# Equivariant graph message passing with segment softmax attention over edges

A Trainium2 kernel in raw Bass, and a series of changes to it. Each change is traced through the code, then its result is given.

The kernel runs as a chain of stages, `prep`, `nodes0`, `edges0`, `nodes1`, `edges1`, `softmax`, `edges2` and `nodes2`, which pass node tables and edge messages through DRAM and keep the attention logits in SBUF. In `edges1` each of 784 steps handles 256 edges: `layer1` on VectorE forms products in `prod1`, TensorE transposes them into `xp`, ScalarE copies them to `pt1`, and `stage1` multiplies them into `op` in PSUM. ScalarE's `sigmoids` and VectorE's `layer2` then read `op`, and ScalarE's `scalar_terms` and `layer2` build `prod2`, which is transposed in the same way and multiplied into `hp` for the message that is stored. The engines run ahead of one another by a few steps, so the loops are entered after a prologue. Counting semaphores that start at `START` = 16 order them, and a wait for `START` plus a step number names the step it needs.

## The inputs

The reference program's inputs, by name, type and shape:

~~~text
x: float32 [12500, 160]
src: int32 [200000]
dst: int32 [200000]
edge_attr_16: float32 [200000, 16]
edge_attr_4: float32 [200000, 4]
node_vec1: float32 [12500, 1]
L0_gnn_Wfc1: float32 [16, 64]
L0_gnn_Wfc2: float32 [64, 192]
L0_gnn_Wsc0: float32 [64, 64]
L0_gnn_Wsc1: float32 [32, 32]
L0_gnn_Wl1_0: float32 [64, 64]
L0_gnn_Wl1_1: float32 [32, 32]
L0_gnn_Wl2_s: float32 [96, 64]
L0_gnn_Wl2_v: float32 [96, 32]
L0_gnn_Wa: float32 [96, 1]
L1_gnn_gamma_s: float32 [64]
L1_gnn_beta_s: float32 [64]
L1_gnn_gamma_v: float32 [32]
L1_gnn_Ws_src: float32 [64, 64]
L1_gnn_Wv_src: float32 [32, 32]
L1_gnn_Ws_dst: float32 [64, 64]
L1_gnn_Wv_dst: float32 [32, 32]
L1_gnn_W_rbf: float32 [16, 224]
L1_gnn_W_alpha: float32 [96, 64]
L1_gnn_alpha_dot: float32 [1, 4, 16]
L1_gnn_Ws_val: float32 [96, 64]
L1_gnn_Wv_val: float32 [128, 32]
L1_gnn_Wg: float32 [64, 32]
L1_gnn_w2_ss: float32 [64]
L1_gnn_w2_sv: float32 [64]
L1_gnn_w2_vs: float32 [32]
L1_gnn_w2_vv0: float32 [32]
L1_gnn_w2_vv1: float32 [32]
L1_gnn_Ws_vlin: float32 [96, 64]
L1_gnn_Wv_vlin: float32 [128, 32]
L1_gnn_Wps: float32 [64, 64]
L1_gnn_Wpv: float32 [32, 32]
~~~

## The kernel

This version passes the check below. Parts that the changes do not touch are left out, as marked.

~~~python
import concourse.bass as bass
from concourse import mybir
from contextlib import ExitStack
import numpy as np
P = 128
N, E = 12500, 200000
CS, CV = 64, 32
D = CS + 3 * CV
DX = CS + 5 * CV
FC, WN0, WN1 = 16, 192, 224
HEADS, AS, AV = 4, 16, 8
HW = AS + 3 * AV
K = 4
NP = 784
NT = 2 * NP
NI = NP // K
NPL = NP + K
NC = 13
NTC = NC * P
NB = 49
NN = NB * 2 * P
T0W = 4 * 96 + 2
T0I = T0W - 1
HR = HEADS * (HW + 1)
SKIP = 16384
BIG = 1.0e30
START = 16
META = 16
EPS = 1e-5
F32 = mybir.dt.float32
I32 = mybir.dt.int32
ALU = mybir.AluOpType
ACT = mybir.ActivationFunctionType
AX = mybir.AxisListType
W_COLS = {}
def wait_alone(eng, sem, value):
    if not isinstance(value, int):
        value = eng.snap(eng.to_reg(value))
    eng.wait_ge(sem, 0)
    eng.wait_ge(sem, value)
class Steps:
    def __init__(self, eng, sem):
        self.eng, self.sem, self.n, self.base = eng, sem, 0, 0
    def did(self, ins):
        ins.then_inc(self.sem, 1)
        self.n += 1
        return self.n
    def after(self, n):
        self.eng.wait_ge(self.sem, self.base + n)
    def after_alone(self, n):
        wait_alone(self.eng, self.sem, self.base + n)
    def link(self, ins):
        self.after(self.did(ins))
def build(nc, x, attr, meta, dstp, esT, wpack, wconst, out):
    top = ExitStack()
    dram = lambda name, shape, dt=F32: nc.dram_tensor(name, shape, dt).ap()
    F = dram("F_table", [NN, D])
    T0 = dram("T0_table", [NN, T0W])
    A = dram("A_table", [NN, DX])
    B = dram("B_table", [NN, DX])
    X1 = dram("X1_nodes", [NN, D])
    H = dram("H_messages", [NP, P, 2 * HR])
    T1 = dram("T1_table", [NN, HR])
    with top:
        sb = lambda name, shape, dt=F32: top.enter_context(nc.sbuf_tensor(name, shape, dt))
# ... lines 66 to 72 left out
        attr_s = sb("attr_s", [P, 2 * NB])
        w1v = sb("w1v", [P, CV])
        w1s = sb("w1s", [96, 160])
        w2v = sb("w2v", [P, CV])
        w2s = sb("w2s", [96, CS])
# ... lines 78 to 83 left out
        W = lambda name: wt[:W_COLS[name][1], W_COLS[name][0]:W_COLS[name][0] + W_COLS[name][2]]
        C = lambda j: wc[:, j:j + 1]
# ... lines 86 to 93 left out
class Stage:
    def __init__(self, nc, name):
        self.nc, self.name, self.stack = nc, name, ExitStack()
# ... lines 97 to 100 left out
    def sb(self, name, shape, dt=F32):
        return self.stack.enter_context(self.nc.sbuf_tensor(f"{self.name}_{name}", shape, dt))
    def ps(self, name, shape, dt=F32):
        return self.stack.enter_context(self.nc.psum_tensor(f"{self.name}_{name}", shape, dt))
    def sem(self, name):
        return self.stack.enter_context(self.nc.semaphore(f"{self.name}_{name}"))
def prep(nc, v):
    wt, wc, ident, iota, tabs, logit = v["wt"], v["wc"], v["ident"], v["iota"], v["tabs"], v["logit"]
    W, C = v["W"], v["C"]
    w1v, w1s, w2v, w2s = v["w1v"], v["w1s"], v["w2v"], v["w2s"]
    dstp = v["dstp"]
    with Stage(nc, "prep") as st:
# ... lines 113 to 122 left out
        single = st.sb("single", [P, NC])
        tp = st.ps("tp", [P, 2, 512])
        gp = st.ps("gp", [96, CV])
        loaded, made, built = st.sem("loaded"), st.sem("made"), st.sem("built")
        turned, kept, cleared, step = st.sem("turned"), st.sem("kept"), st.sem("cleared"), st.sem("step")
# ... lines 128 to 131 left out
        with nc.Block() as block:
            @block.sync
            def _(sp):
                sp.dma_start(wt[:, :], v["wpack"]).then_inc(loaded, 16)
                sp.dma_start(wc[:, :], v["wconst"]).then_inc(loaded, 16)
                sp.dma_start(v["attr_s"][:, :], v["attr"]).then_inc(loaded, 16)
                for k, s in enumerate(shifts):
                    src = dstp[P + 1 + s:P + 1 + s + NTC * P].rearrange("(c p e) -> p c e", p=P, e=P)
                    sp.dma_start(ints[k], src).then_inc(loaded, 16)
                sp.wait_ge(zeroed, 1)
                n = 0
                for table, width in ((T0, T0W), (T1, HR)):
                    flat = table.rearrange("n w -> (n w)").rearrange("(q p w) -> q p w", p=P, w=width)
                    for q in range(2 * NB):
                        sp.dma_start(flat[q], zero[:, :width]).then_inc(cleared, 16)
                        n += 16
                sp.wait_ge(cleared, n)
            @block.gpsimd
            def _(pool):
                nc.gpsimd.memset(ident[:, :], 0.0).then_inc(made, 1)
                nc.gpsimd.iota(iota[:, :], [[1, P]], base=0, channel_multiplier=0,
                               allow_small_or_imprecise_dtypes=True).then_inc(made, 1)
                pool.wait_ge(made, 2)
                nc.gpsimd.affine_select(out=ident[:, :], in_=ident[:, :], compare_op=ALU.not_equal, fill=1.0,
                                        base=0, pattern=[[-1, P]], channel_multiplier=1).then_inc(made, 1)
            @block.vector
            def _(dve):
                V = nc.vector
# ... lines 160 to 166 left out
                s.link(V.tensor_scalar(W("l2s"), W("l2s"), wc[:96, 0:1], None, ALU.mult))
                s.link(V.tensor_scalar(w1v[:, :], W("wv_val"), C(1), None, ALU.mult))
                s.link(V.tensor_scalar(w1s[:, :128], W("w1s"), wc[:96, 2:3], None, ALU.mult))
                s.link(V.tensor_scalar(w2v[:, :], W("wv_vlin"), C(1), W("w2_v"), ALU.mult, ALU.mult))
                s.link(V.tensor_scalar(w2s[:, :], W("ws_vlin"), wc[:96, 2:3], W("w2_s"), ALU.mult, ALU.mult))
# ... lines 172 to 204 left out
            def _(pe):
                pe.wait_ge(loaded, 16 * 8)
                nc.tensor.matmul(gp[:, :], W("ws_valT"), W("wg"), start=True, stop=True).then_inc(gates, 1)
                pe.wait_ge(made, 3)
                pe.wait_ge(built, 1)
                for b, batch in enumerate(batches):
                    if b >= 2:
                        pe.wait_ge(kept, b - 1)
                    for q, (k, c) in enumerate(batch):
                        last = nc.tensor.transpose(tp[:, b % 2, q * P:(q + 1) * P], byt[:, k, c], ident[:, :])
                    last.then_inc(turned, 1)
            @block.scalar
            def _(act):
                flat = tabs[:, :, :].rearrange("p k t -> p (k t)")
                for b, batch in enumerate(batches):
                    act.wait_ge(turned, b + 1)
                    w = len(batch) * P
                    nc.scalar.activation(flat[:, b * 512:b * 512 + w], tp[:, b % 2, :w], ACT.Copy).then_inc(kept, 1)
                act.wait_ge(kept, len(batches))
def nodes0(nc, v):
# ... lines 225 to 227 left out
    with Stage(nc, "nodes0") as st:
# ... lines 229 to 234 left out
        with nc.Block() as block:
            @block.sync
            def _(sp):
                with sp.Fori(0, NB) as b:
                    sp.wait_ge(turned, b)
                    sp.dma_start(xs[:, :, :], x3[bass.ds(b, 1)].rearrange("o p j w -> (o p) j w")).then_inc(loaded, 16)
                    sp.wait_ge(scaled, 2 * b + 2)
                    sp.dma_start(f3[bass.ds(b, 1)].rearrange("o p j w -> (o p) j w"), fs[:, :, :]).then_inc(stored, 16)
                sp.wait_ge(stored, 16 * NB)
            @block.tensor
            def _(pe):
                with pe.Fori(0, NB) as b:
                    pe.wait_ge(loaded, 16 * b + 16)
                    wait_alone(pe, kept, 2 * b)
                    for j in range(2):
                        nc.tensor.transpose(tp[:CS, j, :P], xs[:, j, :CS], ident[:, :])
                        last = nc.tensor.transpose(tp[:96, j, P:], xs[:, j, CS:], ident[:, :])
                    last.then_inc(turned, 1)
                    pe.wait_ge(kept, 2 * b + 2)
                    pe.wait_ge(scaled, 2 * b)
                    for j in range(2):
                        nc.tensor.matmul(fp[:, j, :CS], xT[:CS, j, :P], W("l1_0"), start=True, stop=True)
                        last = nc.tensor.matmul(fp[:, j, CS:], xT[:96, j, P:], W("l1_1"), start=True, stop=True)
                    last.then_inc(product, 1)
            @block.scalar
            def _(act):
                with act.Fori(0, NB) as b:
                    act.wait_ge(turned, b + 1)
                    act.wait_ge(product, b)
                    nc.scalar.activation(xT[:CS, :, :P], tp[:CS, :, :P], ACT.Copy).then_inc(kept, 1)
                    nc.scalar.activation(xT[:96, :, P:], tp[:96, :, P:], ACT.Copy).then_inc(kept, 1)
                    act.wait_ge(product, b + 1)
                    act.wait_ge(stored, 16 * b)
                    for j in range(2):
                        nc.scalar.activation(fs[:, j, :], fp[:, j, :], ACT.Copy,
                                             scale=v["attr_s"][:, bass.ds(2 * b + j, 1)]).then_inc(scaled, 1)
def edges0(nc, v):
    W, iota, tabs = v["W"], v["iota"], v["tabs"]
    with Stage(nc, "edges0") as st:
# ... lines 274 to 295 left out
        with nc.Block() as block:
            @block.sync
            def _(sp):
                with sp.Fori(0, NPL // K) as i:
                    for k in range(K):
                        load_pair(sp, v, rec, es, loaded, gathered, h_done, mid_done, i, k)
                for k in range(K):
                    sp.wait_ge(loaded[k], 32 * (NPL // K))
                    sp.wait_ge(gathered[k], 32 * (NI + (k < 3)))
            @block.gpsimd
            def _(pool):
                def gather(i, k):
                    slot, use = k % K, i + k // K
                    wait_alone(pool, loaded[slot], 32 * use + 32)
                    wait_alone(pool, mid_done, START + K * i + k - K + 1)
                    for j in range(2):
                        nc.gpsimd.indirect_dma_start(feat[:, slot, j, :], None, v["F"], bass.IndirectOffsetOnAxis(
                            ap=rec[:, slot, j:j + 1], axis=0)).then_inc(gathered[slot], 16)
                for k in range(3):
                    gather(0, k)
                with pool.Fori(0, NI) as i:
                    for k in range(K):
                        gather(i, k + 3)
                        scatter(nc, pool, v["T0"], acc, rows, T0W, kept, scattered, i, k)
                scatter_end(pool, scattered)
            @block.scalar
            def _(act):
                act.sem_inc(silu_done, START)
                act.sem_inc(kept, START)
                def silu(i, k):
                    act.wait_ge(h_done, START + K * i + k + 1)
                    act.wait_ge(w_done, START + K * i + k - 1)
                    nc.scalar.activation(hT[:, k % 2, :], hp[:, k % 2, :256], ACT.Silu).then_inc(silu_done, 1)
                for k in range(2):
                    silu(0, k)
                with act.Fori(0, NI) as i:
                    for k in range(K):
                        silu(i, k + 2)
                        keep_sums(nc, act, sp_, acc, rows, T0W, v["rowidx"], sum_done, kept, scattered, i, k)
            @block.tensor
            def _(pe):
# ... lines 337 to 339 left out
                def hidden(i, k):
                    slot = k % K
                    pe.wait_ge(loaded[slot], 32 * (i + k // K) + 32)
                    pe.wait_ge(silu_done, START + K * i + k - 1)
                    nc.tensor.matmul(hp[:, k % 2, :256], W("fc1"), es[:, slot, :], start=True, stop=True).then_inc(h_done, 1)
                def weights(i, k):
                    pe.wait_ge(silu_done, START + K * i + k + 1)
                    pe.wait_ge(mid_done, START + K * i + k - 1)
                    for j in range(2):
                        last = nc.tensor.matmul(wp[:, k % 2, j * WN0:(j + 1) * WN0], hT[:, k % 2, j * P:(j + 1) * P],
                                                W("fc2"), start=True, stop=True)
                    last.then_inc(w_done, 1)
                hidden(0, 0)
                hidden(0, 1)
                weights(0, 0)
                pe.wait_ge(ones, 1)
                with pe.Fori(0, NI) as i:
                    for k in range(K):
# ... lines 358 to 362 left out
            def _(dve):
                V = nc.vector
# ... lines 365 to 370 left out
                PER = 12
# ... lines 372 to 417 left out
def sum_segments(nc, pe, onehot, vals, carry, acc, sums, width, kept, sum_done, i, k):
    q = k % 2
    for j in range(2):
# ... lines 421 to 424 left out
        nc.tensor.matmul(sums[:1, j, :width], carry[:, q, j:j + 1], acc[:, (slot - 1) % K, :width],
                         start=False, stop=True, skip_group_check=True).then_inc(sum_done, 1)
def keep_sums(nc, act, sums, acc, rows, width, rowidx, sum_done, kept, scattered, i, k):
    for j in range(2):
# ... lines 429 to 432 left out
        nc.scalar.activation(rows[:, slot:slot + 1], sums[:, j, width - 1:width], ACT.Copy, bias=float(SKIP))
        nc.scalar.activation(acc[:, slot, :width], sums[:, j, :width], ACT.Copy).then_inc(kept, 1)
def scatter(nc, pool, table, acc, rows, width, kept, scattered, i, k):
    for j in range(2):
# ... lines 437 to 451 left out
def nodes1(nc, v):
# ... lines 453 to 456 left out
    with Stage(nc, "nodes1") as st:
# ... lines 458 to 467 left out
        tp, cp = st.ps("tp", [P, 2, 512]), st.ps("cp", [P, 2, 512])
        xp, abp = st.ps("xp", [P, 2, 256]), st.ps("abp", [P, 2, 512])
        sem = {n: st.sem(n) for n in ("loaded", "turned", "kept", "conv", "varied", "rooted", "x1_done", "norm_done",
                                      "turned2", "kept2", "ab_done", "ab_kept", "stored", "step")}
        with nc.Block() as block:
            @block.sync
            def _(sp):
                with sp.Fori(0, NB) as b:
                    sp.wait_ge(sem["x1_done"], b)
                    sp.dma_start(ts[:, :, :], at(t3, b)).then_inc(sem["loaded"], 16)
                    sp.dma_start(xs[:, :, :], at(x3, b)).then_inc(sem["loaded"], 16)
                    sp.wait_ge(sem["x1_done"], b + 1)
                    sp.dma_start(at(x13, b), x1[:, :, :]).then_inc(sem["stored"], 16)
                    sp.wait_ge(sem["ab_kept"], b + 1)
                    sp.dma_start(at(a3, b), ab[:, :, :DX]).then_inc(sem["stored"], 16)
                    sp.dma_start(at(b3, b), ab[:, :, DX:]).then_inc(sem["stored"], 16)
                sp.wait_ge(sem["stored"], 48 * NB)
            @block.tensor
            def _(pe):
                T = nc.tensor
                with pe.Fori(0, NB) as b:
# ... lines 489 to 496 left out
                    for j in range(2):
                        T.matmul(cp[:, j, :CS], tT[:96, j, :P], W("l2s")[:, :CS], start=True, stop=True)
                        T.matmul(cp[:, j, D:D + 1], tT[:96, j, :P], W("l2s")[:, CS:CS + 1], start=True, stop=True)
                        for m in range(3):
                            T.matmul(cp[:, j, CS + m:D:3], tT[:96, j, (m + 1) * P:(m + 2) * P], W("l2v"), start=True, stop=True)
                        T.matmul(cp[:, j, 164:164 + CS], xT[:CS, j, :P], W("sc0"), start=True, stop=True)
                        last = T.matmul(cp[:, j, 164 + CS:164 + D], xT[:96, j, P:], W("sc1"), start=True, stop=True)
                    last.then_inc(sem["conv"], 1)
                    wait_alone(pe, sem["norm_done"], b + 1)
# ... lines 506 to 510 left out
                    for j in range(2):
                        for o, s_, v_ in ((0, "ws_src", "wv_src"), (DX, "ws_dst", "wv_dst")):
                            T.matmul(abp[:, j, o:o + CS], nT[:CS, j, :P], W(s_), start=True, stop=True)
                            last = T.matmul(abp[:, j, o + CS:o + DX], nT[:96, j, P:], W(v_), start=True, stop=True)
                    last.then_inc(sem["ab_done"], 1)
            @block.scalar
            def _(act):
                S = nc.scalar
                with act.Fori(0, NB) as b:
                    act.wait_ge(sem["turned"], b + 1)
                    S.activation(tT[:96, :, :], tp[:96, :, :], ACT.Copy)
                    S.activation(xT[:CS, :, :P], xp[:CS, :, :P], ACT.Copy)
                    S.activation(xT[:96, :, P:], xp[:96, :, P:], ACT.Copy).then_inc(sem["kept"], 1)
                    act.wait_ge(sem["varied"], 2 * b + 1)
                    S.activation(root[:, :], var[:, :], ACT.Sqrt).then_inc(sem["rooted"], 1)
                    act.wait_ge(sem["varied"], 2 * b + 2)
                    S.activation(root2[:, :, :], var2[:, :, :], ACT.Sqrt).then_inc(sem["rooted"], 1)
                    act.wait_ge(sem["turned2"], b + 1)
                    S.activation(nT[:CS, :, :P], xp[:CS, :, :P], ACT.Copy)
                    S.activation(nT[:96, :, P:], xp[:96, :, P:], ACT.Copy).then_inc(sem["kept2"], 1)
                    act.wait_ge(sem["ab_done"], b + 1)
                    act.wait_ge(sem["stored"], 48 * b)
                    S.activation(ab[:, :, :], abp[:, :, :2 * DX], ACT.Copy).then_inc(sem["ab_kept"], 1)
            @block.vector
            def _(dve):
                V = nc.vector
                s = Steps(dve, sem["step"])
                PER = 29
                with dve.Fori(0, NB) as b:
# ... lines 540 to 544 left out
                    dve.wait_ge(sem["loaded"], 32 * b + 32)
                    s.link(V.tensor_scalar(cnt, ts[:, :, T0W - 2], 1.0, None, ALU.max))
                    s.link(V.reciprocal(rc, cnt))
                    s.link(V.tensor_tensor(r, rc, v["attr_s"][:, bass.ds(2 * b, 2)], ALU.mult))
# ... lines 549 to 588 left out
def edges1(nc, v):
    W = v["W"]
    with Stage(nc, "edges1") as st:
        rec = st.sb("rec", [P, K, META], I32)
        es = st.sb("es", [FC, K, 256])
        msg = st.sb("msg", [P, K, 2, DX])
        yk = st.sb("yk", [P, K, 2, 6])
        pw = st.sb("pw", [P, 2, 2, 2, CS])
        wy = st.sb("wy", [P, 2, 2, CV])
        vy, dot = st.sb("vy", [P, 2, 2, 96]), st.sb("dot", [P, 2, 2, CV])
        ca, cb = st.sb("ca", [P, 2, 2, 96]), st.sb("cb", [P, 2, 2, 96])
        cr = st.sb("cr", [P, 2, 2, 96])
        prod1, prod2 = st.sb("prod1", [P, 2, 2, 512]), st.sb("prod2", [P, 2, 2, 512])
        pt1, pt2 = st.sb("pt1", [P, 2, 512]), st.sb("pt2", [P, 2, 512])
        a_sb = st.sb("a_sb", [P, 2, 2, CS])
        sig = st.sb("sig", [P, 2, 2, 96])
        lr, la = st.sb("lr", [P, 2, 2, CS]), st.sb("la", [P, 2, 2, CS])
        vg = st.sb("vg", [P, 2, 2, 5 * CV])
        hs = st.sb("hs", [P, K, 2, HEADS, HW + 1])
        wp, xp = st.ps("wp", [P, 2, 512]), st.ps("xp", [P, 2, 512])
        op, hp = st.ps("op", [P, 2, 2, 256]), st.ps("hp", [P, 2, 256])
        loaded = [st.sem(f"loaded{k}") for k in range(K)]
        from_src = [st.sem(f"from_src{k}") for k in range(K)]
        from_dst = [st.sem(f"from_dst{k}") for k in range(K)]
        stored = [st.sem(f"stored{k}") for k in range(K)]
        w_done, prod1_done, prod2_done = st.sem("w_done"), st.sem("prod1_done"), st.sem("prod2_done")
        turned, kept, s1_done, sig_done = st.sem("turned"), st.sem("kept"), st.sem("s1_done"), st.sem("sig_done")
        op_read, h_done, h_kept, step = st.sem("op_read"), st.sem("h_done"), st.sem("h_kept"), st.sem("step")
        ones, scal2_done = st.sem("ones"), st.sem("scal2_done")
        with nc.Block() as block:
            @block.sync
            def _(sp):
                load = lambda i, k: load_pair(sp, v, rec, es, loaded, from_dst, w_done, prod1_done, i, k)
                for k in range(K):
                    load(0, k)
                with sp.Fori(0, NI) as i:
                    for k in range(K):
                        load(i, k + K)
                        sp.wait_ge(h_kept, START + K * i + k + 1)
                        sp.dma_start(v["H"][bass.ds(K * i + k, 1)].rearrange("o p w -> (o p) w"),
                                     hs[:, k].rearrange("p j h w -> p (j h w)")).then_inc(stored[k], 16)
                for k in range(K):
                    sp.wait_ge(stored[k], 16 * NI)
                    sp.wait_ge(loaded[k], 32 * (NPL // K))
            @block.gpsimd
            def _(pool):
                def source(i, k):
                    slot, use = k % K, i + k // K
                    wait_alone(pool, loaded[slot], 32 * use + 32)
                    wait_alone(pool, prod1_done, START + K * i + k - K + 1)
                    for j in range(2):
                        nc.gpsimd.indirect_dma_start(msg[:, slot, j, :], None, v["A"], bass.IndirectOffsetOnAxis(
# ... lines 641 to 653 left out
                destination(NI, 0)
                destination(NI, 1)
            @block.scalar
            def _(act):
                S = nc.scalar
                for q in (kept, sig_done, h_kept, scal2_done):
                    act.sem_inc(q, START)
                def keep(pt, u):
                    for j in range(2):
                        act.wait_ge(turned, START + u + j + 1)
                        S.activation(pt[:, j, :], xp[:, j, :], ACT.Copy).then_inc(kept, 1)
                def sigmoids(i, k):
                    q = k % 2
                    act.wait_ge(s1_done, START + K * i + k + 1)
                    act.wait_ge(prod2_done, START + K * i + k - 1)
                    S.activation(a_sb[:, q], op[:, q, :, :CS], ACT.Copy)
                    S.activation(sig[:, q], op[:, q, :, CS:160], ACT.Sigmoid).then_inc(sig_done, 1)
                def scalar_terms(i, k):
                    q = k % 2
                    act.wait_ge(sig_done, START + K * i + k + 1)
                    act.wait_ge(turned, START + 4 * (K * i + k) - 2)
                    for j in range(2):
                        for m in range(4):
                            at = 384 if m == 0 else P * (m - 1)
                            last = S.activation(prod2[:, q, j, at:at + CS], sig[:, q, j, :CS], ACT.Copy,
                                                scale=yk[:, k % K, j, m:m + 1])
                    last.then_inc(scal2_done, 1)
                keep(pt1, 0)
                act.wait_ge(ones, 1)
                sigmoids(0, 0)
                scalar_terms(0, 0)
                keep(pt1, 2)
                sigmoids(0, 1)
                with act.Fori(0, NI) as i:
                    for k in range(K):
                        u = 4 * (K * i + k) + 4
                        keep(pt2, u)
                        scalar_terms(i, k + 1)
                        act.wait_ge(h_done, START + K * i + k + 1)
                        act.wait_ge(stored[k], 16 * i)
                        S.activation(hs[:, k, :, :, :HW], hp[:, :, :D].rearrange("p j (h w) -> p j h w", h=HEADS),
                                     ACT.Copy).then_inc(h_kept, 1)
                        keep(pt1, u + 2)
                        sigmoids(i, k + 2)
            @block.tensor
            def _(pe):
                T = nc.tensor
                for q in (w_done, turned, s1_done, h_done):
                    pe.sem_inc(q, START)
                def weights(i, k):
                    slot = k % K
                    pe.wait_ge(loaded[slot], 32 * (i + k // K) + 32)
                    pe.wait_ge(prod1_done, START + K * i + k - 1)
                    for j in range(2):
                        last = T.matmul(wp[:, k % 2, j * WN1:(j + 1) * WN1], es[:, slot, j * P:(j + 1) * P], W("w_rbf"),
                                        start=True, stop=True)
                    last.then_inc(w_done, 1)
                def turn(prod, u):
                    for j in range(2):
                        pe.wait_ge(kept, START + u + j - 1)
                        for c in range(4):
                            last = T.transpose(xp[:, j, c * P:(c + 1) * P], prod[:, j, c * P:(c + 1) * P], v["ident"][:, :])
                        last.then_inc(turned, 1)
                def stage1(i, k, u):
                    q = k % 2
                    pe.wait_ge(op_read, START + K * i + k - 1)
                    for j in range(2):
                        pe.wait_ge(kept, START + u + j + 1)
                        T.matmul(op[:, q, j, :160], pt1[:96, j, 384:], v["w1s"][:, :], start=True, stop=True)
                        for x in range(3):
                            last = T.matmul(op[:, q, j, 160 + CV * x:192 + CV * x], pt1[:, j, x * P:(x + 1) * P], v["w1v"][:, :],
                                            start=True, stop=True)
                    last.then_inc(s1_done, 1)
                weights(0, 0)
                weights(0, 1)
                for k in range(2):
                    pe.wait_ge(prod1_done, START + k + 1)
                    turn(prod1[:, k], 2 * k)
                    stage1(0, k, 2 * k)
                    if k == 0:
                        weights(0, 2)
                with pe.Fori(0, NI) as i:
                    for k in range(K):
                        u = 4 * (K * i + k) + 4
                        pe.wait_ge(prod2_done, START + K * i + k + 1)
                        pe.wait_ge(scal2_done, START + K * i + k + 1)
                        turn(prod2[:, k % 2], u)
                        weights(i, k + 3)
                        pe.wait_ge(h_kept, START + K * i + k)
                        for j in range(2):
                            pe.wait_ge(kept, START + u + j + 1)
                            heads = hp[:, j, :D].rearrange("p (h w) -> p h w", h=HEADS)
                            T.matmul(heads[:, :, :AS], pt2[:96, j, 384:], v["w2s"][:, :], start=True, stop=True)
                            for x in range(3):
                                last = T.matmul(heads[:, :, AS + AV * x:AS + AV * x + AV], pt2[:, j, x * P:(x + 1) * P], v["w2v"][:, :],
                                                start=True, stop=True)
                        last.then_inc(h_done, 1)
                        pe.wait_ge(prod1_done, START + K * i + k + 3)
                        turn(prod1[:, k % 2], u + 2)
                        stage1(i, k + 2, u + 2)
            @block.vector
            def _(dve):
                V = nc.vector
                for q in (prod1_done, prod2_done, op_read):
                    dve.sem_inc(q, START)
                s = Steps(dve, step)
                s.did(V.memset(prod1[:, :, :, 480:], 0.0))
                s.did(V.memset(prod2[:, :, :, 480:], 0.0))
                s.link(V.memset(hs[:, :, :, :, HW:], 1.0))
                dve.sem_inc(ones, 1)
                PER = 21
                three = lambda ap: ap.rearrange("p j (m u) -> p j m u", m=3)
                over = lambda ap, m: ap.unsqueeze(2).broadcast_to([P, 2, m, ap.shape[-1]])
                blocks = lambda out: out[:, :, :384].rearrange("p j (m w) -> p j m w", m=3)
                by = lambda y, a, n: y[:, :, a:a + 3].unsqueeze(3).broadcast_to([P, 2, 3, n])
                def layer1(i, k):
                    slot, q = k % K, k % 2
                    y = rec[:, slot, 4:].bitcast(F32).rearrange("p (j c) -> p j c", j=2)
                    m, out = msg[:, slot], prod1[:, q]
                    w = wp[:, q, :2 * WN1].rearrange("p (j w) -> p j w", j=2)
                    dve.wait_ge(from_dst[slot], 32 * (i + k // K) + 32)
                    a = s.did(V.tensor_tensor(three(vy[:, 0]), three(m[:, :, CS:D]), by(y, 1, CV), ALU.mult))
                    b = s.did(V.tensor_tensor(three(ca[:, 0]), three(m[:, :, CS + CV:CS + 4 * CV]), by(y, 3, CV), ALU.mult))
                    b = s.did(V.tensor_tensor(three(cb[:, 0]), three(m[:, :, CS + 2 * CV:]), by(y, 2, CV), ALU.mult))
                    s.after(a)
                    a = s.did(V.tensor_reduce(dot[:, 0], vy[:, 0].rearrange("p j (m u) -> p j u m", m=3), AX.X, ALU.add))
                    s.did(V.tensor_copy(yk[:, slot], y))
                    s.after(b)
                    b = s.did(V.tensor_tensor(cr[:, 0], ca[:, 0], cb[:, 0], ALU.subtract))
                    dve.wait_ge(w_done, START + K * i + k + 1)
                    c = s.did(V.tensor_tensor(wy[:, q], w[:, :, 128:160], y[:, :, 0:1].broadcast_to([P, 2, CV]), ALU.mult))
                    d = s.did(V.tensor_tensor(pw[:, q], w[:, :, :2 * CS].rearrange("p j (a u) -> p j a u", a=2),
                                              over(m[:, :, :CS], 2), ALU.mult))
                    dve.wait_ge(turned, START + 4 * (K * i + k) - 8)
                    s.after(b)
                    s.did(V.tensor_tensor(blocks(out)[:, :, :, 96:], three(cr[:, 0]), over(w[:, :, 192:], 3), ALU.mult))
                    s.did(V.tensor_tensor(out[:, :, 448:480], dot[:, 0], w[:, :, 160:192], ALU.mult))
                    s.after(d)
                    s.did(V.tensor_tensor(blocks(out)[:, :, :, CS:96], three(m[:, :, CS:D]), over(wy[:, q], 3), ALU.mult))
                    s.did(V.tensor_tensor(out[:, :, 384:448], pw[:, q, :, 0], y[:, :, 0:1].broadcast_to([P, 2, CS]), ALU.mult))
                    V.tensor_tensor(blocks(out)[:, :, :, :CS], over(pw[:, q, :, 1], 3), by(y, 1, CS), ALU.mult).then_inc(prod1_done, 1)
                def layer2(i, k):
                    slot, q = k % K, k % 2
                    y, out = yk[:, slot], prod2[:, q]
                    dve.wait_ge(sig_done, START + K * i + k + 1)
                    a = s.did(V.tensor_tensor(three(vg[:, q, :, :96]), three(op[:, q, :, 160:]), over(sig[:, q, :, CS:], 3), ALU.mult))
                    V.scalar_tensor_tensor(lr[:, q], op[:, q, :, :CS], 0.2, a_sb[:, q], ALU.mult, ALU.max).then_inc(op_read, 1)
                    dve.wait_ge(turned, START + 4 * (K * i + k) - 2)
                    s.after(a)
                    d = s.did(V.tensor_copy(vg[:, q, :, 96:], vg[:, q, :, :2 * CV]))
                    a = s.did(V.tensor_tensor(three(vy[:, 1]), three(vg[:, q, :, :96]), by(y, 1, CV), ALU.mult))
                    dve.wait_ge(op_read, START + K * i + k + 1)
                    b = s.did(V.tensor_tensor(la[:, q], lr[:, q], W("alpha_dot").unsqueeze(1).broadcast_to([P, 2, CS]), ALU.mult))
                    s.after(d)
                    s.did(V.tensor_tensor(three(ca[:, 1]), three(vg[:, q, :, CV:4 * CV]), by(y, 3, CV), ALU.mult))
                    d = s.did(V.tensor_tensor(three(cb[:, 1]), three(vg[:, q, :, 2 * CV:]), by(y, 2, CV), ALU.mult))
                    s.did(V.tensor_tensor(blocks(out)[:, :, :, CS:96], three(vg[:, q, :, :96]),
                                          y[:, :, 0:1].unsqueeze(3).broadcast_to([P, 2, 3, CV]), ALU.mult))
                    s.after(b)
                    s.did(V.tensor_reduce(out[:, :, 448:480], vy[:, 1].rearrange("p j (m u) -> p j u m", m=3), AX.X, ALU.add))
                    s.did(V.tensor_reduce(v["logit"][:, bass.ds(2 * (K * i + k), 2), :],
                                          la[:, q].rearrange("p j (h a) -> p j h a", h=HEADS), AX.X, ALU.add))
                    s.after(d)
                    V.tensor_tensor(blocks(out)[:, :, :, 96:], three(ca[:, 1]), three(cb[:, 1]), ALU.subtract).then_inc(prod2_done, 1)
                layer1(0, 0)
                layer1(0, 1)
# ... lines 820 to 827 left out
def softmax(nc, v):
    ident, logit = v["ident"], v["logit"]
    seg_open, seg_shut = v["seg_open"], v["seg_shut"]
    with Stage(nc, "softmax") as st:
# ... lines 832 to 838 left out
        back = st.sb("back", [P, 2, NC, HEADS])
        tp = st.ps("tp", [P, 2, 512])
        cp = st.ps("cp", [HEADS, 2, 512])
        bp = st.ps("bp", [P, 2, NC, HEADS])
        turned, kept, tails, cturned, ckept = (st.sem(n) for n in ("turned", "kept", "tails", "cturned", "ckept"))
        carried, bturned, bkept, lowered = (st.sem(n) for n in ("carried", "bturned", "bkept", "lowered"))
# ... lines 845 to 848 left out
        with nc.Block() as block:
            @block.tensor
            def _(pe):
                T = nc.tensor
# ... lines 853 to 878 left out
            def _(act):
                S = nc.scalar
                for c in range(NC):
                    act.wait_ge(turned, c + 1)
                    S.activation(a[:, c].rearrange("p h e -> p (h e)"), tp[:, c % 2, :], ACT.Copy).then_inc(kept, 1)
                for n, (q, g) in enumerate(groups):
                    act.wait_ge(cturned, n + 1)
                    S.activation(lines[:, q, g * P:(g + width(g)) * P], cp[:, n % 2, :width(g) * P], ACT.Copy).then_inc(ckept, 1)
                act.wait_ge(bturned, 1)
                S.activation(back[:, :, :, :], bp[:, :, :, :], ACT.Copy).then_inc(bkept, 1)
                for c in range(NC):
                    act.wait_ge(lowered, c + 1)
                    S.activation(a[:, c], f[:, c], ACT.Exp).then_inc(exped, 1)
                for c in range(NC):
                    act.wait_ge(back_turned, c + 1)
                    S.activation(logit[:, c * P:(c + 1) * P, :].rearrange("p t h -> p h t"),
                                 tp[:, c % 2, :].rearrange("p (h t) -> p h t", h=HEADS), ACT.Copy).then_inc(written, 1)
                act.wait_ge(written, NC)
            @block.vector
            def _(dve):
                V = nc.vector
                s = Steps(dve, step)
                peak = logit[:, :, :].rearrange("p t h -> p (t h)").rearrange("p (c h e) -> p c h e", c=NC, h=HEADS)
                for c in range(NC):
                    dve.wait_ge(kept, c + 1)
                    for h in range(HEADS):
                        s.did(V.tensor_tensor_scan(f[:, c, h], seg_open[:, c], a[:, c, h], -BIG, ALU.add, ALU.max))
                s.after(s.n)
                for c in range(NC):
                    for h in range(HEADS):
                        s.did(V.tensor_tensor_scan(peak[:, c, h, ::-1], seg_shut[:, c, ::-1], f[:, c, h, ::-1], -BIG, ALU.add, ALU.max))
                s.after(s.n)
                s.did(V.tensor_copy(cols[:, 0], f[:, :, :, P - 1]))
# ... lines 912 to 921 left out
                s.link(V.tensor_scalar(block_[:, :, :], block_[:, :, :], 1.0, BIG, ALU.subtract, ALU.mult))
                s.did(V.tensor_tensor_scan(run[:, 0], ahead, tail, -BIG, ALU.add, ALU.max))
                s.did(V.tensor_tensor_scan(run[:, 1, ::-1], behind[:, ::-1], head[:, ::-1], -BIG, ALU.add, ALU.max))
                s.after(s.n)
                s.did(V.memset(given[:, 0, 0:1], -BIG))
# ... lines 927 to 932 left out
                for c in range(NC):
                    for h in range(HEADS):
                        s.did(V.scalar_tensor_tensor(f[:, c, h], v["not_first"][:, c], back[:, 0, c, h:h + 1], peak[:, c, h],
                                                     ALU.add, ALU.max))
                    s.after(s.n)
                    for h in range(HEADS):
                        s.did(V.scalar_tensor_tensor(peak[:, c, h], v["not_last"][:, c], back[:, 1, c, h:h + 1], f[:, c, h],
                                                     ALU.add, ALU.max))
                    s.after(s.n)
                    V.tensor_tensor(f[:, c], a[:, c], peak[:, c], ALU.subtract).then_inc(lowered, 1)
def edges2(nc, v):
    iota, tabs, rowidx = v["iota"], v["tabs"], v["rowidx"]
    with Stage(nc, "edges2") as st:
# ... lines 946 to 956 left out
        with nc.Block() as block:
            @block.sync
            def _(sp):
                with sp.Fori(0, NI) as i:
                    for k in range(K):
                        sp.wait_ge(vals_done, START + K * i + k - K + 1)
                        sp.dma_start(hs[:, k, :], v["H"][bass.ds(K * i + k, 1)].rearrange("o p w -> (o p) w")).then_inc(loaded[k], 16)
            @block.gpsimd
            def _(pool):
                with pool.Fori(0, NI) as i:
                    for k in range(K):
                        scatter(nc, pool, v["T1"], acc, rows, HR, kept, scattered, i, k)
                scatter_end(pool, scattered)
            @block.scalar
            def _(act):
                act.sem_inc(kept, START)
                with act.Fori(0, NI) as i:
                    for k in range(K):
                        for j in range(2):
                            slot = 2 * (k % 2) + j
                            act.wait_ge(sum_done, START + 2 * (K * i + k) + j + 1)
                            act.wait_ge(scattered[slot], 16 * (2 * i + k // 2))
                            nc.scalar.activation(rows[:, slot:slot + 1], rowidx[:, bass.ds(2 * (K * i + k) + j, 1)], ACT.Copy)
                            nc.scalar.activation(acc[:, slot, :], sums[:, j, :HR], ACT.Copy).then_inc(kept, 1)
            @block.tensor
            def _(pe):
                pe.sem_inc(sum_done, START)
                pe.wait_ge(cleared, 1)
                with pe.Fori(0, NI) as i:
                    for k in range(K):
                        pe.wait_ge(vals_done, START + K * i + k + 1)
                        sum_segments(nc, pe, onehot, vals, carry, acc, sums, HR, kept, sum_done, i, k)
            @block.vector
            def _(dve):
                V = nc.vector
# ... lines 992 to 1005 left out
def nodes2(nc, v):
# ... lines 1007 to 1010 left out
    with Stage(nc, "nodes2") as st:
# ... lines 1012 to 1019 left out
        with nc.Block() as block:
            @block.sync
            def _(sp):
                with sp.Fori(0, NB) as b:
                    sp.wait_ge(sem["done"], b)
                    sp.dma_start(ts[:, :, :], at(t3, b)).then_inc(sem["loaded"], 16)
                    sp.dma_start(xs[:, :, :], at(x3, b)).then_inc(sem["loaded"], 16)
                    sp.wait_ge(sem["done"], b + 1)
                    sp.dma_start(at(o3, b), os[:, :, :]).then_inc(sem["stored"], 16)
                sp.wait_ge(sem["stored"], 16 * NB)
            @block.tensor
            def _(pe):
                T = nc.tensor
                with pe.Fori(0, NB) as b:
                    pe.wait_ge(sem["agg_done"], b + 1)
                    for j in range(2):
                        for c in range(2):
                            last = T.transpose(tp[:, j, c * P:(c + 1) * P], agg[:, j, 80 * c:80 * c + 80], ident[:, :])
                    last.then_inc(sem["turned"], 1)
                    pe.wait_ge(sem["kept"], b + 1)
                    for j in range(2):
                        for c in range(2):
                            last = T.matmul(pp[:, j, :D], aT[:, j, c * P:(c + 1) * P], W(f"wp{c}"), start=c == 0, stop=c == 1)
                    last.then_inc(sem["product"], 1)
            @block.scalar
            def _(act):
                with act.Fori(0, NB) as b:
                    act.wait_ge(sem["turned"], b + 1)
                    nc.scalar.activation(aT[:, :, :], tp[:, :, :], ACT.Copy).then_inc(sem["kept"], 1)
                    act.wait_ge(sem["varied"], b + 1)
                    nc.scalar.activation(root[:, :], var[:, :], ACT.Sqrt).then_inc(sem["rooted"], 1)
            @block.vector
            def _(dve):
                V = nc.vector
                s = Steps(dve, sem["step"])
                PER = 8
# ... lines 1056 to 1113 left out
def kernel(**inputs):
# ... lines 1115 to 1149 left out
    aps = {n: nc.dram_tensor(f"in_{n}", a.shape, _mybir.dt.from_np(a.dtype), kind="ExternalInput").ap() for n, a in ins.items()}
    aps["out"] = nc.dram_tensor("out_nodes", (NN, D), _mybir.dt.float32, kind="ExternalOutput").ap()
# ... lines 1152 to 1155 left out
~~~

## The check

Each version is built for the chip and then run in the instruction-level simulator with its race detector on. The run must end, and the outputs must be finite and agree with the reference within bounds. A version can fail by a data race (a PSUM bank conflict among them), a semaphore race, a deadlock, NaN or inf, wrong values, a read of memory that it has not written, or a refusal by the build. The simulator fills memory that was never written with NaN and refuses most reads of bytes that still belong to an earlier tile.

## Change 1, to the kernel above

~~~diff
--- before.py
+++ after.py
@@ -687,8 +687,9 @@
                 with act.Fori(0, NI) as i:
                     for k in range(K):
                         u = 4 * (K * i + k) + 4
+                        act.wait_ge(h_done, START + K * i + k)
                         keep(pt2, u)
-                        scalar_terms(i, k + 1)
+                        sigmoids(i, k + 1)
                         act.wait_ge(h_done, START + K * i + k + 1)
                         act.wait_ge(stored[k], 16 * i)
                         S.activation(hs[:, k, :, :, :HW], hp[:, :, :D].rearrange("p j (h w) -> p j h w", h=HEADS),
~~~

In the ScalarE loop of `edges1` this adds a wait on `h_done` before `keep(pt2, u)` and calls `sigmoids(i, k + 1)` where `scalar_terms(i, k + 1)` was called. Two things are to be checked: whether `scal2_done` still reaches the count the TensorE loop waits for at every step, and whether `sig_done` still rises once per step, so that its counts name the step that `layer2` reads.

The TensorE loop waits `pe.wait_ge(scal2_done, START + K * i + k + 1)`, which is 17 in its first trip and 18 in its second. ScalarE starts this semaphore at 16, and the only call left, `scalar_terms(0, 0)`, makes it 17. The count 18 never comes, so TensorE would stop in the second trip.

The prologue's `sigmoids(0, 1)` raises `sig_done` to 18, and the first trip calls `sigmoids(0, 1)` again, so three increments stand for two steps. `layer2` of step 1 waits only for that 18 before it reads `op[:, 1]`, one whole 2048-byte bank. The repeat waits for `s1_done` 18 and `prod2_done` 16, both already met. The `keep(pt2, u)` in front of it leads back on VectorE no further than `prod2_done` 17, which is step 0, and the new `h_done` wait asks for the starting 16.

ScalarE and VectorE therefore read one bank with nothing between them. The PSUM page of the Trainium skill counts that as a collision, reads included. It lies in the first trip, ahead of the stall.

Verdict: it fails with a data race.

Result: the version failed with a data race.

~~~text
PsumBankConflict: PSUM bank conflict (core 0): Activation READ(edges1_op) and the earlier DVE READ(edges1_op) both use PSUM bank 5, partitions 0-31, and nothing orders them: the earlier instruction is DVE instruction #11955 and engine Activation is only synchronized with DVE instructions through #11940. Two engines may not access one 2048-byte PSUM bank within the same 32-partition quadrant at the same time, reads included and whether or not their bytes overlap (here partitions 0-127 on DVE and 0-127 on Activation): the bank is one single-ported RAM per partition and the hardware does not arbitrate. On trn2 the NEFF runs to completion and NRT reports TRAINIUM_NC_ERROR_TYPE_PSUM_COLLISION (NRT_EXEC_COMPLETED_WITH_ERR, code 1004), a colliding read can return corrupted data and a colliding Activation or DVE write is mostly dropped; measured for every pairing of a PE write, an Activation read or write and a DVE read or write in one block, clean across quadrants and across banks. Order the two with a semaphore wait, or put them on different banks. (neuron-cc's scheduler fences such pairs, in a pass concourse does not run; Tile serializes the accesses to each PSUM bank.)
[cut]
~~~

## Change 2, to the kernel above

~~~diff
--- before.py
+++ after.py
@@ -29,6 +29,7 @@
 EPS = 1e-5
 F32 = mybir.dt.float32
 I32 = mybir.dt.int32
+BF16 = mybir.dt.bfloat16
 ALU = mybir.AluOpType
 ACT = mybir.ActivationFunctionType
 AX = mybir.AxisListType
@@ -606,7 +607,7 @@
         vg = st.sb("vg", [P, 2, 2, 5 * CV])
         hs = st.sb("hs", [P, K, 2, HEADS, HW + 1])
         wp, xp = st.ps("wp", [P, 2, 512]), st.ps("xp", [P, 2, 512])
-        op, hp = st.ps("op", [P, 2, 2, 256]), st.ps("hp", [P, 2, 256])
+        op, hp = st.ps("op", [P, 2, 512]), st.ps("hp", [P, 2, 256])
         loaded = [st.sem(f"loaded{k}") for k in range(K)]
         from_src = [st.sem(f"from_src{k}") for k in range(K)]
         from_dst = [st.sem(f"from_dst{k}") for k in range(K)]
@@ -666,10 +667,8 @@
                     q = k % 2
                     act.wait_ge(s1_done, START + K * i + k + 1)
                     act.wait_ge(prod2_done, START + K * i + k - 1)
-                    S.activation(a_sb[:, q], op[:, q, :, :CS], ACT.Copy)
-                    S.activation(sig[:, q], op[:, q, :, CS:160], ACT.Sigmoid).then_inc(sig_done, 1)
-                def scalar_terms(i, k):
-                    q = k % 2
+                    S.activation(a_sb[:, q], op[:, :, :CS], ACT.Copy)
+                    S.activation(sig[:, q], op[:, :, CS:160], ACT.Sigmoid).then_inc(sig_done, 1)
                     act.wait_ge(sig_done, START + K * i + k + 1)
                     act.wait_ge(turned, START + 4 * (K * i + k) - 2)
                     for j in range(2):
@@ -680,21 +679,21 @@
                     last.then_inc(scal2_done, 1)
                 keep(pt1, 0)
                 act.wait_ge(ones, 1)
+                act.wait_ge(prod1_done, START + 1)
                 sigmoids(0, 0)
-                scalar_terms(0, 0)
+                act.wait_ge(s1_done, START + 1)
                 keep(pt1, 2)
-                sigmoids(0, 1)
                 with act.Fori(0, NI) as i:
                     for k in range(K):
                         u = 4 * (K * i + k) + 4
+                        act.wait_ge(h_done, START + K * i + k)
                         keep(pt2, u)
-                        scalar_terms(i, k + 1)
+                        sigmoids(i, k + 1)
                         act.wait_ge(h_done, START + K * i + k + 1)
                         act.wait_ge(stored[k], 16 * i)
                         S.activation(hs[:, k, :, :, :HW], hp[:, :, :D].rearrange("p j (h w) -> p j h w", h=HEADS),
                                      ACT.Copy).then_inc(h_kept, 1)
                         keep(pt1, u + 2)
-                        sigmoids(i, k + 2)
             @block.tensor
             def _(pe):
                 T = nc.tensor
@@ -715,30 +714,30 @@
                             last = T.transpose(xp[:, j, c * P:(c + 1) * P], prod[:, j, c * P:(c + 1) * P], v["ident"][:, :])
                         last.then_inc(turned, 1)
                 def stage1(i, k, u):
-                    q = k % 2
-                    pe.wait_ge(op_read, START + K * i + k - 1)
+                    pe.wait_ge(op_read, START + K * i + k)
+                    pe.wait_ge(sig_done, START + K * i + k)
                     for j in range(2):
                         pe.wait_ge(kept, START + u + j + 1)
-                        T.matmul(op[:, q, j, :160], pt1[:96, j, 384:], v["w1s"][:, :], start=True, stop=True)
+                        T.matmul(op[:, j, :160], pt1[:96, j, 384:], v["w1s"][:, :], start=True, stop=True)
                         for x in range(3):
-                            last = T.matmul(op[:, q, j, 160 + CV * x:192 + CV * x], pt1[:, j, x * P:(x + 1) * P], v["w1v"][:, :],
+                            last = T.matmul(op[:, j, 160 + CV * x:192 + CV * x], pt1[:, j, x * P:(x + 1) * P], v["w1v"][:, :],
                                             start=True, stop=True)
                     last.then_inc(s1_done, 1)
                 weights(0, 0)
                 weights(0, 1)
-                for k in range(2):
-                    pe.wait_ge(prod1_done, START + k + 1)
-                    turn(prod1[:, k], 2 * k)
-                    stage1(0, k, 2 * k)
-                    if k == 0:
-                        weights(0, 2)
+                pe.wait_ge(prod1_done, START + 1)
+                turn(prod1[:, 0], 0)
+                stage1(0, 0, 0)
+                weights(0, 2)
+                pe.wait_ge(prod1_done, START + 2)
+                turn(prod1[:, 1], 2)
                 with pe.Fori(0, NI) as i:
                     for k in range(K):
                         u = 4 * (K * i + k) + 4
                         pe.wait_ge(prod2_done, START + K * i + k + 1)
                         pe.wait_ge(scal2_done, START + K * i + k + 1)
                         turn(prod2[:, k % 2], u)
-                        weights(i, k + 3)
+                        stage1(i, k + 1, u - 2)
                         pe.wait_ge(h_kept, START + K * i + k)
                         for j in range(2):
                             pe.wait_ge(kept, START + u + j + 1)
@@ -748,9 +747,9 @@
                                 last = T.matmul(heads[:, :, AS + AV * x:AS + AV * x + AV], pt2[:, j, x * P:(x + 1) * P], v["w2v"][:, :],
                                                 start=True, stop=True)
                         last.then_inc(h_done, 1)
+                        weights(i, k + 3)
                         pe.wait_ge(prod1_done, START + K * i + k + 3)
                         turn(prod1[:, k % 2], u + 2)
-                        stage1(i, k + 2, u + 2)
             @block.vector
             def _(dve):
                 V = nc.vector
@@ -796,8 +795,8 @@
                     slot, q = k % K, k % 2
                     y, out = yk[:, slot], prod2[:, q]
                     dve.wait_ge(sig_done, START + K * i + k + 1)
-                    a = s.did(V.tensor_tensor(three(vg[:, q, :, :96]), three(op[:, q, :, 160:]), over(sig[:, q, :, CS:], 3), ALU.mult))
-                    V.scalar_tensor_tensor(lr[:, q], op[:, q, :, :CS], 0.2, a_sb[:, q], ALU.mult, ALU.max).then_inc(op_read, 1)
+                    a = s.did(V.tensor_tensor(three(vg[:, q, :, :96]), three(op[:, :, 160:256]), over(sig[:, q, :, CS:], 3), ALU.mult))
+                    V.scalar_tensor_tensor(lr[:, q], op[:, :, :CS], 0.2, a_sb[:, q], ALU.mult, ALU.max).then_inc(op_read, 1)
                     dve.wait_ge(turned, START + 4 * (K * i + k) - 2)
                     s.after(a)
                     d = s.did(V.tensor_copy(vg[:, q, :, 96:], vg[:, q, :, :2 * CV]))
~~~

This keeps one copy of `op` instead of two, merges `scalar_terms` into `sigmoids`, moves `stage1` and `weights` within the TensorE loop, and defines `BF16`. Two things are to be checked: whether `stage1` overwrites `op` only after `sigmoids` and `layer2` have read the previous step, and whether `pt1` still holds the right step's transposes when the moved `stage1` reads it.

`op` is now `[P, 2, 512]`: `j` picks a bank and every step uses both. `stage1` of step m waits for `op_read` and `sig_done` at `START` + m. Each rises once per step, on the second read of `op` in `layer2` and in `sigmoids`, on queues that are strict FIFO, so the counts cover all readers of step m−1. The readers stay apart too: `layer2` waits for its own step's `sig_done`, and the next `sigmoids` waits for `s1_done`, posted after that `op_read`.

`keep(pt1, 2)` posts `kept` 19 and 20 for step 1, and the first trip's `stage1(0, 1, 2)` waits for exactly these. Both sides advance by four per trip. `keep(pt1, u + 2)` overwrites `pt1` only after `sigmoids(i, k + 1)` has waited for the `s1_done` of the last matmul that reads it.

No circle forms: that first `stage1` needs `op_read` and `sig_done` at 17, both from step 0, and only then does `sigmoids(0, 1)` need `s1_done` 18. `weights` still runs once per trip, and the `prod1_done` wait behind it names a step of `layer1` whose `w_done` count was posted before this trip.

Verdict: it passes the check.

Result: the version passed the check.

## Change 3, to the kernel above

This one passes the check and is taken as given; later changes start from it.

~~~diff
--- before.py
+++ after.py
@@ -29,6 +29,7 @@
 EPS = 1e-5
 F32 = mybir.dt.float32
 I32 = mybir.dt.int32
+BF16 = mybir.dt.bfloat16
 ALU = mybir.AluOpType
 ACT = mybir.ActivationFunctionType
 AX = mybir.AxisListType
@@ -607,6 +608,7 @@
         hs = st.sb("hs", [P, K, 2, HEADS, HW + 1])
         wp, xp = st.ps("wp", [P, 2, 512]), st.ps("xp", [P, 2, 512])
         op, hp = st.ps("op", [P, 2, 2, 256]), st.ps("hp", [P, 2, 256])
+        idle, idle_out = st.sb("idle", [P, 512], BF16), st.ps("idle_out", [P, 512])
         loaded = [st.sem(f"loaded{k}") for k in range(K)]
         from_src = [st.sem(f"from_src{k}") for k in range(K)]
         from_dst = [st.sem(f"from_dst{k}") for k in range(K)]
@@ -700,6 +702,9 @@
                 T = nc.tensor
                 for q in (w_done, turned, s1_done, h_done):
                     pe.sem_inc(q, START)
+                def keep_warm(n):
+                    for _ in range(n):
+                        T.matmul(idle_out[:, :], idle[:, :P], idle[:, :], start=True, stop=True)
                 def weights(i, k):
                     slot = k % K
                     pe.wait_ge(loaded[slot], 32 * (i + k // K) + 32)
@@ -724,6 +729,7 @@
                             last = T.matmul(op[:, q, j, 160 + CV * x:192 + CV * x], pt1[:, j, x * P:(x + 1) * P], v["w1v"][:, :],
                                             start=True, stop=True)
                     last.then_inc(s1_done, 1)
+                pe.wait_ge(ones, 1)
                 weights(0, 0)
                 weights(0, 1)
                 for k in range(2):
@@ -738,6 +744,7 @@
                         pe.wait_ge(prod2_done, START + K * i + k + 1)
                         pe.wait_ge(scal2_done, START + K * i + k + 1)
                         turn(prod2[:, k % 2], u)
+                        keep_warm(3)
                         weights(i, k + 3)
                         pe.wait_ge(h_kept, START + K * i + k)
                         for j in range(2):
@@ -750,6 +757,7 @@
                         last.then_inc(h_done, 1)
                         pe.wait_ge(prod1_done, START + K * i + k + 3)
                         turn(prod1[:, k % 2], u + 2)
+                        keep_warm(3)
                         stage1(i, k + 2, u + 2)
             @block.vector
             def _(dve):
@@ -759,6 +767,7 @@
                 s = Steps(dve, step)
                 s.did(V.memset(prod1[:, :, :, 480:], 0.0))
                 s.did(V.memset(prod2[:, :, :, 480:], 0.0))
+                s.did(V.memset(idle[:, :], 1.0))
                 s.link(V.memset(hs[:, :, :, :, HW:], 1.0))
                 dve.sem_inc(ones, 1)
                 PER = 21
~~~

## Change 4, on top of change 3

~~~diff
--- before.py
+++ after.py
@@ -689,8 +689,9 @@
                 with act.Fori(0, NI) as i:
                     for k in range(K):
                         u = 4 * (K * i + k) + 4
+                        act.wait_ge(h_done, START + K * i + k)
                         keep(pt2, u)
-                        scalar_terms(i, k + 1)
+                        sigmoids(i, k + 1)
                         act.wait_ge(h_done, START + K * i + k + 1)
                         act.wait_ge(stored[k], 16 * i)
                         S.activation(hs[:, k, :, :, :HW], hp[:, :, :D].rearrange("p j (h w) -> p j h w", h=HEADS),
~~~

With the `keep_warm` matmuls in place, this adds a ScalarE wait on `h_done` before `keep(pt2, u)` and puts `sigmoids(i, k + 1)` in place of `scalar_terms(i, k + 1)`. Two things are to be checked: whether every step's `prod2` still receives its scalar terms and its `scal2_done` increment, and whether each step's `a_sb`, `sig` and `sig_done` are produced once and in step order.

Step 1's scalar terms are due in `prod2[:, 1]`. The one remaining call, `scalar_terms(0, 0)`, fills `prod2[:, 0]` and takes `scal2_done` from 16 to 17. TensorE's second trip waits for 18, so step 1 gets no terms and TensorE would stop there. The `keep_warm` matmuls raise no semaphore and order nothing here.

Every trip now holds `sigmoids(i, k + 1)` and `sigmoids(i, k + 2)`, after a prologue that already ran steps 0 and 1. The first trip thus writes `a_sb[:, 1]` and `sig[:, 1]` again from `op[:, 1]`. The prologue's pass posted `sig_done` 18, and `layer2` of step 1 waits for no more before its `scalar_tensor_tensor` reads `op[:, 1]` and posts `op_read` 18.

The second pass has waited for `h_done` 16, `turned` 22, `s1_done` 18 and `prod2_done` 16. Of VectorE's work these follow `layer2` only through step 0, by `prod2_done` 17 ahead of `turned` 22. Both engines read one PSUM bank unordered in the first trip, before the stall; the PSUM page of the Trainium skill calls that a collision.

Verdict: it fails with a data race.

Result: the version failed with a data race.

~~~text
PsumBankConflict: PSUM bank conflict (core 0): Activation READ(edges1_op) and the earlier DVE READ(edges1_op) both use PSUM bank 5, partitions 0-31, and nothing orders them: the earlier instruction is DVE instruction #11956 and engine Activation is only synchronized with DVE instructions through #11941. Two engines may not access one 2048-byte PSUM bank within the same 32-partition quadrant at the same time, reads included and whether or not their bytes overlap (here partitions 0-127 on DVE and 0-127 on Activation): the bank is one single-ported RAM per partition and the hardware does not arbitrate. On trn2 the NEFF runs to completion and NRT reports TRAINIUM_NC_ERROR_TYPE_PSUM_COLLISION (NRT_EXEC_COMPLETED_WITH_ERR, code 1004), a colliding read can return corrupted data and a colliding Activation or DVE write is mostly dropped; measured for every pairing of a PE write, an Activation read or write and a DVE read or write in one block, clean across quadrants and across banks. Order the two with a semaphore wait, or put them on different banks. (neuron-cc's scheduler fences such pairs, in a pass concourse does not run; Tile serializes the accesses to each PSUM bank.)
[cut]
~~~
